# A change to a kernel

A Trainium2 kernel in Tile for eight cores. Each change is traced through the code before it is run; then its result is given, and at the end why.

## The inputs

From the reference program:

~~~python
kernel_name = 'mk_prb_d1_jaxref_r4_74f626'
~~~

The reference program's inputs, by name, type and shape, before any split over the cores:

~~~text
L0_attn_x: bfloat16 [2, 2048, 256]
L0_attn_W_in: bfloat16 [768, 256]
L0_attn_W_out: bfloat16 [256, 256]
L0_ffn_ln_w: bfloat16 [256]
L0_ffn_ln_b: bfloat16 [256]
L0_ffn_router_w: bfloat16 [256, 8]
L0_ffn_gate_w: bfloat16 [8, 256, 512]
L0_ffn_up_w: bfloat16 [8, 256, 512]
L0_ffn_down_w: bfloat16 [8, 512, 256]
L0_ffn_sh_gate: bfloat16 [256, 512]
L0_ffn_sh_up: bfloat16 [256, 512]
L0_ffn_sh_down: bfloat16 [512, 256]
~~~

## The kernel

This version passes the check below.

~~~python
import numpy as np
import ml_dtypes
from concourse import mybir
import concourse.bass as bass
from concourse.libnrt import CoreAddress
from concourse.replica_groups import get_dma_mask_from_physical, logical_to_physical_core_id
BF = mybir.dt.bfloat16
FH = mybir.dt.float16
F32 = mybir.dt.float32
I32 = mybir.dt.int32
U32 = mybir.dt.uint32
AF = mybir.ActivationFunctionType
ALU = mybir.AluOpType
AX = mybir.AxisListType
NT = 4
NE = 8
BS = 64
NOV = 7
NSLOT = (NE + NOV) * BS
R2 = float(np.sqrt(2.0))
def input_shard_spec():
    return {"L0_attn_x": ("core_a", ("core_b", "hbm"), None)}
def _consts():
    j = np.arange(6, dtype=np.float32)
    alpha = (j + 1.0) ** (-1.5)
    tail = np.flip(np.cumsum(np.flip(alpha)))
    b = np.concatenate([np.zeros(1, np.float32), tail[1:].astype(np.float32), np.zeros(5, np.float32)])
    beta = (b / b.sum()).astype(np.float64)[1:6] * np.array([1, 1, 4, 1, 4.0])
    k = np.arange(128)
    ident = np.eye(128)
    strict = (k[:, None] < k[None, :]).astype(np.float64)
    mask = np.ones((128, 256))
    mask[:, :128] = (k[:, None] <= k[None, :])
    sel = np.zeros((128, 4, 65))
    sel[:, 0, [0, 32, 64]] = 1.0 / 256
    sel[:, 1, [0, 32, 64]] = -1.0
    sel[64, 2, 64] = -1.0
    sel[32, 3, 32] = -1.0
    cb = np.concatenate([ident, sel.reshape(128, 260), strict, mask], 1).astype(ml_dtypes.bfloat16)
    rev = np.tile(np.arange(8, 0, -1.0), (128, 1))
    a = np.tile(np.arange(8) * 64.0, (128, 1))
    jthr = np.tile((np.arange(7) + 1) * 64.0, (128, 1))
    jidx = np.tile(np.arange(7) * 1.0, (128, 1))
    one8 = np.ones((128, 8))
    bet = np.tile(np.repeat(beta, 2), (128, 1))
    pcol = k[:, None] + 128.0 * np.arange(8)[None, :]
    bcol = np.zeros((128, 1))
    bcol[:80, 0] = np.repeat(beta, 16)
    betb = np.tile(np.repeat(beta, 16), (128, 1))
    ch = (k[:, None] // 16 == np.arange(8)[None, :]).astype(np.float16)
    neg1 = -np.ones((128, 1))
    cf = np.concatenate([rev, a, jthr, jidx, one8, bet, pcol, bcol, neg1, betb], 1).astype(np.float32)
    msk = np.zeros((8, 128, 8), np.float32)
    for p in range(8):
        for r in range(8):
            if r // 4 == p // 4 and r < p:
                msk[p, :, r] = 1.0
    return cb, ch, cf, msk, beta
def kernel(tc, ins, outs):
    nc = tc.nc
    out = outs[0]
    V, S, G, T = nc.vector, nc.scalar, nc.gpsimd, nc.tensor
    cb_np, ch_np, cf_np, msk_np, beta = _consts()
    cb_d = nc.inline_tensor(cb_np, "cbf")
    ch_d = nc.inline_tensor(ch_np, "cfh")
    cf_d = nc.inline_tensor(cf_np, "cff")
    msk_d = nc.inline_tensor(msk_np, "cmsk")
    groups = [list(range(8))]
    with tc.sbuf_pool(name="sb", bufs=1) as sb, \
         tc.psum_pool(name="pst", bufs=2) as pst, \
         tc.psum_pool(name="psm", bufs=4) as psm, \
         tc.psum_pool(name="psf", bufs=1) as psf, \
         tc.tile_pool(name="dr", bufs=1, space=bass.MemoryType.DRAM) as dr:
        x = sb.tile([128, NT, 256], BF, name="x")
        xin = ins["L0_attn_x"][0].rearrange("(t p) d -> p t d", p=128)
        for h in range(2):
            nc.sync.dma_start(out=x[:, 2 * h:2 * h + 2], in_=xin[:, 2 * h:2 * h + 2])
        ca_ = sb.tile([128, 388], BF, name="ca_")
        nc.scalar.dma_start(out=ca_[:], in_=cb_d[:, 0:388])
        cb = sb.tile([128, 384], BF, name="cb")
        wio = sb.tile([128, 8, 256], BF, name="wio", tag="b4k")
        nc.sync.dma_start(out=wio[:, 0:6], in_=ins["L0_attn_W_in"].rearrange("(c p) d -> p c d", p=128))
        nc.sync.dma_start(out=cb[:], in_=cb_d[:, 388:772])
        rt = sb.tile([128, 2, NE], BF, name="rt")
        lw = sb.tile([128, 2], BF, name="lw")
        lb = sb.tile([128, 2], BF, name="lb")
        nc.sync.dma_start(out=rt[:], in_=ins["L0_ffn_router_w"].rearrange("(k p) e -> p k e", p=128))
        with nc.allow_non_contiguous_dma(reason="two tiny vectors"):
            nc.sync.dma_start(out=lw[:], in_=ins["L0_ffn_ln_w"].rearrange("(k p) -> p k", p=128))
            nc.sync.dma_start(out=lb[:], in_=ins["L0_ffn_ln_b"].rearrange("(k p) -> p k", p=128))
        wbc = sb.tile([128, 256], BF, name="wbc")
        bbc = sb.tile([128, 256], BF, name="bbc")
        nc.sync.dma_start(out=wbc[:], in_=ins["L0_ffn_ln_w"][:].partition_broadcast(128))
        nc.sync.dma_start(out=bbc[:], in_=ins["L0_ffn_ln_b"][:].partition_broadcast(128))
        cf = sb.tile([128, cf_np.shape[1]], F32, name="cf")
        nc.sync.dma_start(out=cf[:], in_=cf_d[:, :])
        ch = sb.tile([128, ch_np.shape[1]], FH, name="ch")
        nc.sync.dma_start(out=ch[:], in_=ch_d[:, :])
        shg = sb.tile([128, 2, 512], BF, name="shg")
        shu = sb.tile([128, 2, 512], BF, name="shu")
        shd = sb.tile([128, 4, 256], BF, name="shd")
        nc.sync.dma_start(out=shg[:], in_=ins["L0_ffn_sh_gate"].rearrange("(k p) f -> p k f", p=128))
        nc.sync.dma_start(out=shu[:], in_=ins["L0_ffn_sh_up"].rearrange("(k p) f -> p k f", p=128))
        nc.sync.dma_start(out=shd[:], in_=ins["L0_ffn_sh_down"].rearrange("(c p) d -> p c d", p=128))
        nc.sync.dma_start(out=wio[:, 6:8], in_=ins["L0_attn_W_out"].rearrange("(c p) d -> p c d", p=128))
        pid = nc.sync.partition_id()
        msk = sb.tile([128, 8], F32, name="msk")
        nc.sync.dma_start(out=msk[:], in_=msk_d[bass.ds(pid, 1)].rearrange("a p r -> (a p) r"))
        W = sb.tile([128, NE, 3072], BF, name="W")
        for e in range(NE):
            nc.sync.dma_start(out=W[:, e, 0:1024].rearrange("p (k f) -> p k f", k=2),
                              in_=ins["L0_ffn_gate_w"][e].rearrange("(k p) f -> p k f", p=128))
            nc.sync.dma_start(out=W[:, e, 1024:2048].rearrange("p (k f) -> p k f", k=2),
                              in_=ins["L0_ffn_up_w"][e].rearrange("(k p) f -> p k f", p=128))
            nc.sync.dma_start(out=W[:, e, 2048:3072].rearrange("p (c d) -> p c d", c=4),
                              in_=ins["L0_ffn_down_w"][e].rearrange("(c p) d -> p c d", p=128))
        ident = ca_[:, 0:128]
        strict = cb[:, 0:128]
        mask = cb[:, 128:384]
        ones = cb[:, 256:384]
        selb = ca_[:, 128:388].rearrange("p (a b) -> p a b", a=4)
        cor = sb.tile([128, 2, 65], FH, name="cor")
        G.tensor_copy(cor[:], selb[:, 2:4])
        identh = sb.tile([128, 128], FH, name="identh")
        identf = sb.tile([128, 128], F32, name="identf")
        iota_ = sb.tile([128, NSLOT], FH, name="iota")
        maskh_ = sb.tile([128, 256], FH, name="maskh")
        iota = iota_[:]
        maskh = maskh_[:]
        onesh = maskh_[:, 128:256]
        o = [0]
        def take(n):
            o[0] += n
            return cf[:, o[0] - n:o[0]]
        rev, cA, jthr, jidx, one8, bet10, pcol, bcol, neg1, betb = [take(n) for n in (8, 8, 7, 7, 8, 10, 8, 1, 1, 80)]
        warm = sb.tile([128, 1], F32, name="warm")
        G.memset(warm[:], 0.0)
        S.activation(warm[:], warm[:], AF.Silu)
        mhalf = sb.tile([128, 2, NT], F32, name="mhalf")
        G.memset(mhalf[:], -0.5)
        Sf = sb.tile([128, NT, 5, 16], F32, name="Sf")
        onesf = sb.tile([128, 1], F32, name="onesf")
        G.memset(onesf[:], 1.0)
        mine = sb.tile([128, 16], F32, name="mine")
        G.memset(mine[:], 0.0)
        F4 = dict(tag="f4", bufs=11)
        wz = sb.tile([128, 512], BF, name="wz", tag="tr")
        V.memset(wz[:], 0.0)
        pf = [psf.tile([128, 2, 256], F32, name=f"pf{i}") for i in range(2)]
        scr = [a[:].rearrange("p a b -> p (a b)") for a in pf]
        def dummy(n):
            for i in range(n):
                T.matmul(scr[1], lhsT=wz[:, 0:128], rhs=wz[:], start=True, stop=True)
        ms = tc.manual_schedule(engines={mybir.EngineType.PE, mybir.EngineType.Pool, mybir.EngineType.DVE, mybir.EngineType.Activation})
        ms.__enter__()
        dummy(6)
        st = sb.tile([128, NT, 6], F32, name="st")
        mv = sb.tile([128, NT, 2], F32, name="mv")
        for t in range(NT):
            V.bn_stats(st[:, t, :], x[:, t, :])
        for t in range(NT):
            V.bn_aggr(mv[:, t, :], st[:, t, :])
        mean = mv[:, :, 0]
        var = mv[:, :, 1]
        v2 = sb.tile([128, 2, NT], F32, name="v2")
        xT = sb.tile([128, 2, 512], BF, name="xT")
        ps = pst.tile([128, 2, 512], BF, name="tp")
        for k in range(2):
            for t in range(NT):
                T.transpose(ps[:, k, t * 128:(t + 1) * 128], x[:, t, k * 128:(k + 1) * 128], ident)
        V.tensor_scalar(v2[:, 0, :], var, 1e-5, None, op0=ALU.add)
        V.tensor_copy(xT[:, 0, :], ps[:, 0, :])
        V.scalar_tensor_tensor(v2[:, 1, :], v2[:, 0, :], 1e-5, var, op0=ALU.mult, op1=ALU.add)
        V.tensor_copy(xT[:, 1, :], ps[:, 1, :])
        rs = sb.tile([128, 2, NT], F32, name="rs")
        G.tensor_tensor(rs[:, 1], v2[:, 1], mhalf[:, 1], op=ALU.pow)
        G.tensor_tensor(rs[:, 0], v2[:, 0], mhalf[:, 0], op=ALU.pow)
        rs4 = sb.tile([128, NT], F32, name="rs4")
        G.tensor_scalar(rs4[:], rs[:, 0], 0.25, None, op0=ALU.mult)
        G.iota(iota, [[1, NSLOT]], base=0, channel_multiplier=0, allow_small_or_imprecise_dtypes=True)
        G.tensor_copy(identf[:], ident)
        G.tensor_copy(identh[:], ident)
        G.tensor_copy(maskh, mask)
        WT = sb.tile([128, 2, 1024], BF, name="WT")
        for k in range(2):
            ps = pst.tile([128, 768], BF, name="tp")
            for c in (2, 3, 4, 5, 0, 1):
                T.transpose(ps[:, c * 128:(c + 1) * 128], wio[:, c, k * 128:(k + 1) * 128], ident)
            if k == 0:
                S.copy(WT[:, k, 0:768], ps[:])
            else:
                V.tensor_copy(WT[:, k, 0:768], ps[:])
        mr = sb.tile([65, 512], FH, name="mr")
        mh = sb.tile([65, 512], FH, name="mh")
        sr = sb.tile([65, 768], FH, name="sr")
        sh_ = sb.tile([65, 768], FH, name="sh_")
        pm = scr[0][0:65, :]
        def rowsum(o_, i, rhs, last):
            for k in range(2):
                T.matmul(o_, lhsT=selb[:, i], rhs=rhs(k), start=(k == 0), stop=(last and k == 1))
        rowsum(pm, 0, lambda k: xT[:, k, :], True)
        pm2_ = psm.tile([128, 512], F32, name="mm")
        pm2 = pm2_[0:65, :]
        rowsum(pm2, 0, lambda k: xT[:, k, :], False)
        S.copy(mh[:], pm)
        HI, LO = 1.0 - 1e-6, -1.0 + 1e-6
        TK = [sb.tile([128, 1024], F32, name=f"TK{p}", **F4) for p in range(5)]
        vv = sb.tile([128, NT, 256], BF, name="vv")
        wr = sb.tile([128, 2, 2, NE], F32, name="wr")
        whl = sb.tile([128, 2, 2, 2, NE], BF, name="whl")
        V.tensor_tensor(wr[:, :, 0], rt[:], lw[:].unsqueeze(2).to_broadcast([128, 2, NE]), op=ALU.mult)
        V.tensor_tensor(wr[:, :, 1], rt[:], lb[:].unsqueeze(2).to_broadcast([128, 2, NE]), op=ALU.mult)
        nf = sb.tile([128, NT, 256], BF, name="nf", tag="nf")
        def z1(t):
            V.tensor_scalar(nf[:, t, :], x[:, t, :], mv[:, t, 0:1], rs[:, 1, t:t + 1], op0=ALU.subtract, op1=ALU.mult)
        V.tensor_copy(whl[:, :, 0], wr[:])
        z1(0)
        V.tensor_tensor(whl[:, :, 1], wr[:], whl[:, :, 0], op=ALU.subtract)
        for t in (1, 2, 3):
            z1(t)
        pkv = []
        def main(t):
            ps = psm.tile([128, 512], F32, name="mm")
            pkv.append(ps)
            for k in range(2):
                T.matmul(ps[:], lhsT=xT[:, k, t * 128:(t + 1) * 128], rhs=WT[:, k, 256:768], start=(k == 0), stop=False)
        def rank3(t):
            ps = pkv[t]
            T.matmul(ps[:], lhsT=mr[:, t * 128:(t + 1) * 128], rhs=sr[:, 256:768], start=False, stop=True)
            S.activation(TK[0][:, t * 256:(t + 1) * 256], ps[:, 0:256], AF.Copy, scale=rs4[:, t:t + 1])
            S.activation(vv[:, t, :], ps[:, 256:512], AF.Copy, scale=rs[:, 0, t:t + 1])
        pw_ = scr[1][0:65, :]
        rowsum(pw_, 1, lambda k: WT[:, k, 256:768], True)
        pr = psm.tile([128, 6, 2, NE], F32, name="mm")
        for t in range(NT):
            for k in range(2):
                T.matmul(pr[:, t], lhsT=xT[:, k, t * 128:(t + 1) * 128], rhs=whl[:, k, :, 0], start=(k == 0), stop=(k == 1))
        for k in range(2):
            T.matmul(pr[:, 4:6], lhsT=ones, rhs=whl[:, k], start=(k == 0), stop=(k == 1))
        S.copy(sh_[:, 256:768], pw_)
        T.matmul(pm2, lhsT=cor[0:65, 0], rhs=mh[:], start=False, stop=True)
        S.copy(mr[:], pm2)
        rowsum(pm, 1, lambda k: WT[:, k, 256:768], False)
        T.matmul(pm, lhsT=cor[0:65, 1], rhs=sh_[:, 256:768], start=False, stop=True)
        S.copy(sr[:, 256:768], pm)
        main(0)
        main(1)
        s1c0 = sb.tile([128, 2, NE], F32, name="s1c0")
        lg = sb.tile([128, NT, NE], F32, name="lg")
        B3 = [128, NT, NE]
        mx = sb.tile([128, NT], F32, name="mx")
        sc = sb.tile([128, NT], F32, name="sc")
        eq = sb.tile([128, NT, NE], F32, name="eq")
        m2 = sb.tile([128, NT], F32, name="m2")
        oh = sb.tile([128, NT, NE], BF, name="oh")
        def nmul(w_, op, a, b):
            V.tensor_tensor(nf[:, a:b], nf[:, a:b], w_[:].unsqueeze(1).to_broadcast([128, b - a, 256]), op=op)
        V.tensor_copy(s1c0[:], pr[:, 4])
        nmul(wbc, ALU.mult, 0, 1)
        V.tensor_tensor(s1c0[:], pr[:, 5], s1c0[:], op=ALU.add)
        nmul(bbc, ALU.add, 0, 1)
        V.tensor_tensor(lg[:], mean.unsqueeze(2).to_broadcast(B3), s1c0[:, 0:1, :].to_broadcast(B3), op=ALU.mult)
        nmul(wbc, ALU.mult, 1, 2)
        V.tensor_tensor(lg[:], pr[:, 0:4, 0, :], lg[:], op=ALU.subtract)
        nmul(bbc, ALU.add, 1, 2)
        V.tensor_tensor(lg[:], pr[:, 0:4, 1, :], lg[:], op=ALU.add)
        nmul(wbc, ALU.mult, 2, 3)
        V.tensor_tensor(lg[:], lg[:], rs[:, 1, :].unsqueeze(2).to_broadcast(B3), op=ALU.mult)
        nmul(bbc, ALU.add, 2, 3)
        V.tensor_tensor(lg[:], lg[:], s1c0[:, 1:2, :].to_broadcast(B3), op=ALU.add)
        nmul(wbc, ALU.mult, 3, 4)
        V.tensor_reduce(mx[:], lg[:], axis=AX.X, op=ALU.max)
        nmul(bbc, ALU.add, 3, 4)
        V.tensor_tensor(eq[:], lg[:], mx[:].unsqueeze(2).to_broadcast(B3), op=ALU.is_equal)
        ra = sb.tile([128, 2, NT], F32, name="ra")
        V.scalar_tensor_tensor(ra[:, 0], mean, -1.0, rs[:, 0], op0=ALU.mult, op1=ALU.mult)
        V.tensor_tensor(eq[:], eq[:], rev.unsqueeze(1).to_broadcast(B3), op=ALU.mult)
        V.tensor_scalar(ra[:, 1], rs[:, 0], 1.0, None, op0=ALU.add)
        V.tensor_reduce(m2[:], eq[:], axis=AX.X, op=ALU.max)
        V.tensor_tensor(oh[:], rev.unsqueeze(1).to_broadcast(B3), m2[:].unsqueeze(2).to_broadcast(B3), op=ALU.is_equal)
        nfT = sb.tile([128, 2, 512], BF, name="nfT")
        rank3(0)
        main(2)
        rank3(1)
        ps = pst.tile([128, 2, 512], BF, name="tp")
        for k in range(2):
            for t in range(NT):
                T.transpose(ps[:, k, t * 128:(t + 1) * 128], nf[:, t, k * 128:(k + 1) * 128], ident)
        V.tensor_copy(nfT[:].rearrange("p k s -> p (k s)"), ps[:].rearrange("p k s -> p (k s)"))
        rank3(2)
        S.activation(sc[:], mx[:], AF.Tanh, scale=0.5)
        V.tensor_scalar(sc[:], sc[:], 0.5, 0.5, op0=ALU.mult, op1=ALU.add)
        main(3)
        rank3(3)
        pk = pst.tile([128, NT + 1, NE], F32, name="tp")
        for t in range(NT):
            T.matmul(pk[:, NT, :], lhsT=ones, rhs=oh[:, t, :], start=(t == 0), stop=(t == NT - 1))
        for t in range(NT):
            for t2 in range(t):
                T.matmul(pk[:, t, :], lhsT=ones, rhs=oh[:, t2, :], start=(t2 == 0), stop=False)
            T.matmul(pk[:, t, :], lhsT=strict, rhs=oh[:, t, :], start=(t == 0), stop=True)
        B7 = [128, NE, NOV]
        B78 = [128, NOV, NE]
        g7 = sb.tile([128, NE, NOV], F32, name="g7")
        g8 = sb.tile([128, NOV, NE], F32, name="g8")
        ob = sb.tile([128, NE], F32, name="ob")
        cum = sb.tile([128, NE], F32, name="cum")
        bv = sb.tile([128, NE], F32, name="bv")
        ab = sb.tile([128, NE], F32, name="ab")
        sl = sb.tile([128, NT, NE], F32, name="sl")
        slf = sb.tile([128, NT], F32, name="slf")
        slh = sb.tile([128, NT], FH, name="slh")
        slb = sb.tile([128, 512], FH, name="slb")
        eb = sb.tile([128, NOV], F32, name="eb")
        ebi = sb.tile([128, NOV], I32, name="ebi")
        ebi2 = sb.tile([128, NOV], I32, name="ebi2")
        V.tensor_scalar(TK[0][:], TK[0][:], HI, LO, op0=ALU.min, op1=ALU.max)
        V.tensor_tensor(g7[:], pk[:, NT, :].unsqueeze(2).to_broadcast(B7), jthr.unsqueeze(1).to_broadcast(B7), op=ALU.is_gt)
        V.tensor_reduce(ob[:], g7[:], axis=AX.X, op=ALU.add)
        V.tensor_tensor_scan(cum[:], one8, ob[:], 0.0, op0=ALU.mult, op1=ALU.add)
        V.tensor_tensor(bv[:], cum[:], ob[:], op=ALU.subtract)
        V.tensor_tensor(g8[:], cum[:].unsqueeze(1).to_broadcast(B78), jidx.unsqueeze(2).to_broadcast(B78), op=ALU.is_le)
        V.tensor_scalar(bv[:], bv[:], 64.0, 448.0, op0=ALU.mult, op1=ALU.add)
        V.tensor_reduce(eb[:], g8[:], axis=AX.X, op=ALU.add)
        V.tensor_tensor(ab[:], cA, bv[:], op=ALU.subtract)
        V.tensor_scalar(ebi[:], eb[:], 7.0, None, op0=ALU.min)
        V.scalar_tensor_tensor(sl[:], pk[:, 0:NT, :], 64.0, ab[:].unsqueeze(1).to_broadcast(B3), op0=ALU.is_lt, op1=ALU.mult)
        V.tensor_tensor(sl[:], pk[:, 0:NT, :], sl[:], op=ALU.add)
        sq = [sb.tile([128, 1024], F32, name=n_, **F4) for n_ in ("sqk", "w4k", "ddk")]
        hs = sb.tile([128, 4, 512], BF, name="hs", **F4)
        sg4 = []
        def shared(c):
            pg = psm.tile([128, 512], F32, name="mm")
            for k in range(2):
                T.matmul(pg[:], lhsT=shg[:, k, c * 128:(c + 1) * 128], rhs=nfT[:, k, :], start=(k == 0), stop=(k == 1))
            pu = psm.tile([128, 512], F32, name="mm")
            for k in range(2):
                T.matmul(pu[:], lhsT=shu[:, k, c * 128:(c + 1) * 128], rhs=nfT[:, k, :], start=(k == 0), stop=(k == 1))
            sg = sb.tile([128, 512], BF, name="sg", tag="sg", bufs=2)
            S.activation(sg[:], pg[:], AF.Silu)
            sg4.append((pu, sg))
        def hsm(c):
            pu, sg = sg4[c]
            V.tensor_tensor(hs[:, c, :], pu[:], sg[:], op=ALU.mult)
        P = sb.tile([128, NT, NSLOT], BF, name="P", tag="P8")
        def perm(t):
            V.tensor_scalar(P[:, t, :], iota, slf[:, t:t + 1], sc[:, t:t + 1], op0=ALU.is_equal, op1=ALU.mult)
        shared(0)
        shared(1)
        S.activation(sq[0][:], TK[0][:], AF.Square, scale=R2)
        hsm(0)
        V.tensor_tensor(sl[:], sl[:], bv[:].unsqueeze(1).to_broadcast(B3), op=ALU.add)
        hsm(1)
        V.tensor_tensor(sl[:], sl[:], oh[:], op=ALU.mult)
        shared(2)
        shared(3)
        V.tensor_scalar(TK[1][:], sq[0][:], -1.0, None, op0=ALU.add)
        V.tensor_reduce(slf[:], sl[:], axis=AX.X, op=ALU.add)
        V.tensor_copy(slh[:], slf[:])
        hsm(2)
        perm(0)
        perm(1)
        hsm(3)
        perm(2)
        perm(3)
        ps = pst.tile([128, 2, 256], BF, name="tp")
        for k in range(2):
            for c in range(2):
                T.transpose(ps[:, k, c * 128:(c + 1) * 128], wio[:, 6 + c, k * 128:(k + 1) * 128], ident)
        S.copy(WT[:, :, 768:1024], ps[:])
        TV = sb.tile([128, 5, NT, 256], BF, name="TV")
        vflat = vv[:].rearrange("p t c -> p (t c)")
        tr = sb.tile([128, 64, 8], F32, name="tr", tag="tr")
        def tv(eng, p):
            eng.tensor_tensor(TV[:, p].rearrange("p t c -> p (t c)"), TK[p][:], vflat, op=ALU.mult)
        def hsumP(p):
            k4 = TK[p][:].rearrange("p (a d) -> p a d", d=16)
            G.tensor_tensor(tr[:], k4[:, :, 0:8], k4[:, :, 8:16], op=ALU.add)
            G.tensor_tensor(tr[:, :, 0:4], tr[:, :, 0:4], tr[:, :, 4:8], op=ALU.add)
            G.tensor_tensor(tr[:, :, 0:2], tr[:, :, 0:2], tr[:, :, 2:4], op=ALU.add)
            t4 = tr[:].rearrange("p (a h) d -> p a h d", h=16)
            G.tensor_tensor(Sf[:, :, p, :], t4[:, :, :, 0], t4[:, :, :, 1], op=ALU.add)
        def hsumV(p):
            V.tensor_reduce(Sf[:, :, p, :], TK[p][:].rearrange("p (a h d) -> p a h d", h=16, d=16), axis=AX.X, op=ALU.add)
        allt = sb.tile([128, 8, 16], F32, name="allt")
        exch = tc.collective(replica_groups=groups, shared_outs=[allt[:]], sems=1)
        cc = exch.__enter__()
        tv(G, 0)
        hsumP(0)
        tv(G, 1)
        hsumP(1)
        def f4(n_, dt=F32):
            return sb.tile([128, 1024], dt, name=n_, **F4)
        TQ = [f4("TQ0"), f4("TQ1"), None, None, None]
        sqq = [f4("sqq"), f4("w4q"), None]
        TQ[2] = f4("TQ2")
        sqq[2] = f4("ddq")
        TQ[3] = f4("TQ3")
        TQ[4] = f4("TQ4")
        TL = [f4(f"TL{p}", FH) for p in range(5)]
        TH = [sb.tile([128, 1024], FH, name=f"TH{p}", tag="th", bufs=5) for p in range(5)]
        pq_ = scr[1][0:65, 0:256]
        rowsum(pq_, 1, lambda k: WT[:, k, 0:256], True)
        pq2 = scr[0][0:65, 0:256]
        rowsum(pq2, 1, lambda k: WT[:, k, 0:256], False)
        S.copy(sh_[:, 0:256], pq_)
        prs = psm.tile([128, 512], F32, name="mm")
        for t in range(NT):
            T.matmul(prs[:, t * 128:(t + 1) * 128], lhsT=rs4[:, t:t + 1].to_broadcast([128, 128]), rhs=identf, start=True, stop=True)
        rbc = sb.tile([128, 512], F32, name="rbc")
        S.copy(rbc[:], prs[:])
        T.matmul(pq2, lhsT=cor[0:65, 1], rhs=sh_[:, 0:256], start=False, stop=True)
        S.copy(sr[:, 0:256], pq2)
        pqs = []
        for h in range(2):
            ps = psm.tile([128, 512], F32, name="mm")
            pqs.append(ps)
            hsl = slice(h * 128, (h + 1) * 128)
            for k in range(2):
                T.matmul(ps[:], lhsT=WT[:, k, hsl], rhs=xT[:, k, :], start=(k == 0), stop=False)
        V.scalar_tensor_tensor(TK[2][:], TK[1][:], -0.5, TK[0][:], op0=ALU.add, op1=ALU.mult)
        for h in range(2):
            hsl = slice(h * 128, (h + 1) * 128)
            T.matmul(pqs[h][:], lhsT=sr[:, hsl], rhs=mr[:], start=False, stop=True)
            V.tensor_tensor(TQ[0][:, h * 512:(h + 1) * 512], pqs[h][:], rbc[:], op=ALU.mult)
        S.activation(sq[1][:], TK[1][:], AF.Square, scale=R2)
        S.activation(TK[3][:], sq[1][:], AF.Identity, bias=neg1, scale=1.0)
        tv(G, 2)
        tv(G, 3)
        V.scalar_tensor_tensor(sq[2][:], sq[1][:], -0.5, TK[1][:], op0=ALU.add, op1=ALU.subtract)
        V.tensor_scalar(TQ[0][:], TQ[0][:], HI, LO, op0=ALU.min, op1=ALU.max)
        V.tensor_tensor(TK[4][:], sq[2][:], TK[0][:], op=ALU.mult)
        tv(V, 4)
        xsT = sb.tile([128, 2, NSLOT], BF, name="xsT")
        for c0, c1 in ((0, 512), (512, NSLOT)):
            for k in range(2):
                ps = psm.tile([128, c1 - c0], F32, name="mm")
                for t in range(NT):
                    T.matmul(ps[:], lhsT=nf[:, t, k * 128:(k + 1) * 128], rhs=P[:, t, c0:c1], start=(t == 0), stop=(t == NT - 1))
                S.copy(xsT[:, k, c0:c1], ps[:])
        psl = pst.tile([128, 512], F32, name="tp")
        for t in range(NT):
            T.matmul(psl[:, t * 128:(t + 1) * 128], lhsT=slh[:, t:t + 1].to_broadcast([128, 128]), rhs=identh[:], start=True, stop=True)
        S.copy(slb[:], psl[:])
        for t in range(NT):
            for c in range(4):
                T.matmul(pf[t // 2][:, t % 2, :], lhsT=hs[:, c, t * 128:(t + 1) * 128], rhs=shd[:, c, :], start=(c == 0 and t % 2 == 0), stop=False)
        def wov(j):
            w_ = sb.tile([128, 3072], BF, name="wov", tag="wov", bufs=3)[:] if j < 3 else W[:, j - 3, :]
            er = nc.sync.value_load((ebi if j < 3 else ebi2)[0:1, j:j + 1], min_val=0, max_val=7)
            nc.sync.dma_start(out=w_[:, 0:1024].rearrange("p (k f) -> p k f", k=2),
                              in_=ins["L0_ffn_gate_w"][bass.ds(er, 1)].rearrange("a (k p) f -> p (a k) f", p=128))
            nc.sync.dma_start(out=w_[:, 1024:2048].rearrange("p (k f) -> p k f", k=2),
                              in_=ins["L0_ffn_up_w"][bass.ds(er, 1)].rearrange("a (k p) f -> p (a k) f", p=128))
            nc.sync.dma_start(out=w_[:, 2048:3072].rearrange("p (c d) -> p c d", c=4),
                              in_=ins["L0_ffn_down_w"][bass.ds(er, 1)].rearrange("a (c p) d -> p (a c) d", p=128))
            return w_
        wo_ = [wov(j) for j in range(3)]
        def wgt(b, o_, n_):
            if b < NE:
                return W[:, b, o_:o_ + n_]
            return wo_[b - NE][:, o_:o_ + n_]
        def gu(i):
            blks = [2 * i, 2 * i + 1] if i < 7 else [14]
            nb = len(blks)
            pg = psm.tile([128, 2, 4, BS], F32, name="mm")
            pu = psm.tile([128, 2, 4, BS], F32, name="mm")
            for pp, off in ((pg, 0), (pu, 1024)):
                for j, b in enumerate(blks):
                    for c in range(4):
                        for k in range(2):
                            T.matmul(pp[:, j, c, :], lhsT=wgt(b, off + k * 512 + c * 128, 128), rhs=xsT[:, k, b * BS:(b + 1) * BS], start=(k == 0), stop=(k == 1))
            sg = sb.tile([128, 2, 4, BS], BF, name="sgr", tag="sg", bufs=2)
            hb = sb.tile([128, 2, 4, BS], BF, name="hb", bufs=2)
            S.activation(sg[:, 0:nb], pg[:, 0:nb], AF.Silu)
            V.tensor_tensor(hb[:, 0:nb], pu[:, 0:nb], sg[:, 0:nb], op=ALU.mult)
            return i, blks, hb
        ysl = []
        PT = sb.tile([128, 8, 512], BF, name="PT", tag="P8")
        def mkpt(*ii):
            for i in ii:
                V.tensor_scalar(PT[:, i, :], slb[:], pcol[:, i:i + 1], None, op0=ALU.is_equal)
        def comb(i, ts=range(NT)):
            n_ = 128 if i < 7 else 64
            for t in ts:
                T.matmul(pf[t // 2][:, t % 2, :], lhsT=PT[0:n_, i, t * 128:(t + 1) * 128], rhs=ysl[i][0:n_, :], start=False, stop=False)
        def down(a):
            i, blks, hb = a
            nb = len(blks)
            py = psm.tile([128, 256], F32, name="mm")
            for c in range(4):
                for j, b in enumerate(blks):
                    T.matmul(py[j * 64:(j + 1) * 64, :], lhsT=hb[:, j, c, :], rhs=wgt(b, 2048 + c * 256, 256), start=(c == 0), stop=(c == 3))
            ys = sb.tile([128, 256], BF, name="ys", bufs=7)
            S.copy(ys[0:64 * nb, :], py[0:64 * nb, :])
            ysl.append(ys)
        base = sb.tile([128, NT, 256], F32, name="base", tag="b4k")
        def bas(t):
            S.activation(base[:, t, :], x[:, t, :], AF.Identity, scale=ra[:, 1, t:t + 1], bias=ra[:, 0, t:t + 1])
        SH = sb.tile([128, NT, 80], FH, name="SH")
        SL = sb.tile([128, NT, 80], FH, name="SL")
        Sb = sb.tile([128, NT, 80], F32, name="Sb", tag="tr")
        carB = sb.tile([128, 16], F32, name="carB")
        tot_ = []
        def tots(c0, t0):
            if not tot_:
                tot_.append(psm.tile([128, 32], F32, name="mm"))
            for p in range(5):
                for h in range(2):
                    j = c0 + p * 2 + h
                    for t in (0, 1):
                        T.matmul(tot_[0][:, j:j + 1], lhsT=TV[:, p, t0 + t, h * 128:(h + 1) * 128], rhs=ones[:, 0:1], start=(t == 0), stop=(t == 1))
        hsumV(2)
        hsumP(3)
        b0 = gu(0)
        hsumV(4)
        bas(0)
        bas(1)
        S.activation(sqq[0][:], TQ[0][:], AF.Square, scale=R2)
        b1 = gu(1)
        tots(0, 0)
        down(b0)
        tots(16, 2)
        S.copy(TH[0][:], TQ[0][:])
        G.tensor_tensor(Sb[:], Sf[:].rearrange("p t a b -> p t (a b)"), betb.unsqueeze(1).to_broadcast([128, NT, 80]), op=ALU.mult)
        G.tensor_copy(SH[:], Sb[:])
        G.tensor_tensor(SL[:], Sb[:], SH[:], op=ALU.subtract)
        b2 = gu(2)
        for t in range(NT):
            T.matmul(tot_[0][0:80, 26:27], lhsT=Sf[:, t].rearrange("p a b -> p (a b)"), rhs=onesf[:], start=(t == 0), stop=(t == NT - 1))
        totA = sb.tile([128, 10], F32, name="totA")
        V.tensor_copy(totA[:], tot_[0][:, 0:10])
        V.tensor_tensor(mine[:, 0:10], tot_[0][:, 16:26], totA[:], op=ALU.add)
        V.tensor_copy(mine[0:80, 10:11], tot_[0][0:80, 26:27])
        V.tensor_tensor(carB[:, 0:10], totA[:], bet10, op=ALU.mult)
        V.tensor_copy(ebi2[:], ebi[:])
        (recv,) = cc.sems
        inc = cc.remote_dma_broadcast_einops(allt[:], mine[:], remote_sem=recv, repeat="R p f -> S p R f")
        cc.wait_inc(recv, inc, acquire=[allt[:]])
        exch.__exit__(None, None, None)
        down(b1)
        wo_ += [wov(j) for j in range(3, 7)]
        bas(2)
        bas(3)
        V.tensor_scalar(TQ[1][:], sqq[0][:], -1.0, None, op0=ALU.add)
        S.activation(sqq[1][:], TQ[1][:], AF.Square, scale=R2)
        V.scalar_tensor_tensor(TQ[2][:], TQ[1][:], -0.5, TQ[0][:], op0=ALU.add, op1=ALU.mult)
        b3 = gu(3)
        S.copy(TH[1][:], TQ[1][:])
        G.tensor_tensor(TL[0][:], TQ[0][:], TH[0][:], op=ALU.subtract)
        G.tensor_tensor(TL[1][:], TQ[1][:], TH[1][:], op=ALU.subtract)
        V.scalar_tensor_tensor(sqq[2][:], sqq[1][:], -0.5, TQ[1][:], op0=ALU.add, op1=ALU.subtract)
        down(b2)
        ksc = sb.tile([128, NT, 80], F32, name="ksc", **F4)
        psk = pst.tile([128, NT, 80], F32, name="tp")
        for s_ in (SH, SL):
            T.matmul(psk[:], lhsT=maskh[:, 0:128], rhs=s_[:], start=(s_ is SH), stop=False)
            for t in range(NT - 1):
                T.matmul(psk[:, t + 1:NT, :], lhsT=onesh, rhs=s_[:, t:t + 1, :].to_broadcast([128, NT - 1 - t, 80]), start=False, stop=False)
        cm = sb.tile([128, 16, 8], F32, name="cm")
        V.tensor_tensor(cm[:], allt[:].rearrange("p r f -> p f r"), msk[:].unsqueeze(1).to_broadcast([128, 16, 8]), op=ALU.mult)
        car = sb.tile([128, 16], F32, name="car")
        V.tensor_reduce(car[:], cm[:], axis=AX.X, op=ALU.add)
        V.tensor_tensor(car[:, 0:10], car[:, 0:10], bet10, op=ALU.mult)
        V.tensor_tensor(carB[:, 0:10], carB[:, 0:10], car[:, 0:10], op=ALU.add)
        V.tensor_tensor(car[:, 10:11], car[:, 10:11], bcol, op=ALU.mult)
        cdh = sb.tile([128, 1], FH, name="cdh")
        cdl = sb.tile([128, 1], FH, name="cdl")
        V.tensor_copy(cdh[:], car[:, 10:11])
        V.tensor_tensor(cdl[:], car[:, 10:11], cdh[:], op=ALU.subtract)
        b4 = gu(4)
        S.copy(TH[2][:], TQ[2][:])
        G.tensor_tensor(TL[2][:], TQ[2][:], TH[2][:], op=ALU.subtract)
        down(b3)
        psq = pst.tile([128, NT, 5, 16], F32, name="tp")
        def qsum(p):
            for t in range(NT):
                for h in range(2):
                    for Tq in (TH, TL):
                        T.matmul(psq[:, t, p, h * 8:h * 8 + 8], lhsT=Tq[p][:, h * 512 + t * 128:h * 512 + t * 128 + 128], rhs=ch[:], start=(Tq is TH), stop=(Tq is TL))
        accs = [None, None]
        pend, pacc = [], []
        def numer(p, hf):
            t0 = 2 * hf
            ca = carB if hf else car
            pc = psm.tile([128, 2, 256], F32, name="mm")
            for h in range(2):
                hsl = slice(h * 128, (h + 1) * 128)
                T.matmul(pc[:, h, :], lhsT=TV[:, p, t0, hsl], rhs=mask[:, 0:256], start=True, stop=False)
                T.matmul(pc[:, h, 128:256], lhsT=TV[:, p, t0 + 1, hsl], rhs=mask[:, 0:128], start=False, stop=True)
            cs = sb.tile([128, 2, 256], BF, name="cs", bufs=3)
            for h in range(2):
                j = p * 2 + h
                S.activation(cs[:, h, :], pc[:, h, :], AF.Identity, bias=ca[:, j:j + 1], scale=float(beta[p]))
            pend.append((p, hf, cs))
            if len(pend) > 1:
                flush()
        def addup():
            while pacc:
                hf, pr_ = pacc.pop(0)
                V.tensor_tensor(accs[hf][:], accs[hf][:], pr_[:], op=ALU.add)
        def flush():
            p, hf, cs = pend.pop(0)
            pr_ = sb.tile([128, 2, 256], BF, name="prod", bufs=6)
            (G if hf and p < 3 else V).tensor_tensor(pr_[:], TH[p][:].rearrange("p (h s) -> p h s", h=2)[:, :, hf * 256:hf * 256 + 256], cs[:], op=ALU.mult)
            addup()
            if p == 0:
                accs[hf] = pr_
            else:
                pacc.append((hf, pr_))
        def prb(hf):
            pb = pst.tile([128, 2, 256], F32, name="tp")
            for h in range(2):
                for t in range(2):
                    T.matmul(pb[:, h, t * 128:(t + 1) * 128], lhsT=rdx[:, 2 * hf + t, h * 8:(h + 1) * 8, :].rearrange("p a b -> p (a b)"), rhs=ident, start=True, stop=True)
            return pb
        def norm(hf, pb):
            oT = sb.tile([128, 2, 256], BF, name="oT", bufs=2)
            V.tensor_tensor(oT[:], accs[hf][:], pb[:], op=ALU.mult)
            return oT
        def proj(hf, oT, dst):
            for t in range(2):
                for h in range(2):
                    T.matmul(pf[hf][:, t, :], lhsT=oT[:, h, t * 128:(t + 1) * 128], rhs=WT[:, h, 768:1024], start=False, stop=(h == 1 and t == 1))
            for t in range(2):
                V.tensor_tensor(dst[:, 2 * hf + t, :], pf[hf][:, t, :], base[:, 2 * hf + t, :], op=ALU.add)
        numer(0, 0)
        S.activation(TQ[3][:], sqq[1][:], AF.Identity, bias=neg1, scale=1.0)
        V.tensor_tensor(TQ[4][:], sqq[2][:], TQ[0][:], op=ALU.mult)
        V.tensor_copy(TH[3][:], TQ[3][:])
        G.tensor_tensor(TL[3][:], TQ[3][:], TH[3][:], op=ALU.subtract)
        b5 = gu(5)
        numer(1, 0)
        down(b4)
        V.tensor_copy(TH[4][:], TQ[4][:])
        G.tensor_tensor(TL[4][:], TQ[4][:], TH[4][:], op=ALU.subtract)
        for c_ in (cdh, cdl):
            T.matmul(psk[:], lhsT=c_[0:80, :].to_broadcast([80, 128]), rhs=identh[0:80, 0:80].unsqueeze(1).to_broadcast([80, NT, 80]), start=False, stop=(c_ is cdl))
        S.copy(ksc[:], psk[:])
        numer(2, 0)
        mkpt(0, 1)
        qsum(0)
        numer(3, 0)
        down(b5)
        qsum(1)
        numer(4, 0)
        mkpt(2, 3)
        qsum(2)
        b6 = gu(6)
        numer(0, 1)
        qsum(3)
        qsum(4)
        dpr = sb.tile([128, NT, 5, 16], F32, name="dpr", **F4)
        rd = sb.tile([128, NT, 16], F32, name="rd")
        V.tensor_tensor(dpr[:], psq[:], ksc[:].rearrange("p t (a b) -> p t a b", a=5), op=ALU.mult)
        V.tensor_reduce(rd[:], dpr[:].rearrange("p t a b -> p t b a"), axis=AX.X, op=ALU.add)
        V.tensor_scalar(rd[:], rd[:], 1e-7, None, op0=ALU.add)
        V.reciprocal(rd[:], rd[:])
        rdx = sb.tile([128, NT, 16, 16], BF, name="rdx", **F4)
        V.tensor_copy(rdx[:], rd[:].unsqueeze(3).to_broadcast([128, NT, 16, 16]))
        numer(1, 1)
        down(b6)
        comb(0)
        comb(1)
        b7 = gu(7)
        numer(2, 1)
        mkpt(4, 5, 6, 7)
        comb(2)
        comb(3)
        down(b7)
        numer(3, 1)
        pbA = prb(0)
        oTA = norm(0, pbA)
        pbB = prb(1)
        rdB = sb.tile([128, 2, 256], BF, name="rdB", tag="rbc")
        fin = sb.tile([128, NT, 256], BF, name="fin", tag="nf")
        numer(4, 1)
        S.copy(rdB[:], pbB[:])
        for i in range(4, 8):
            comb(i, (0, 1))
        flush()
        addup()
        proj(0, oTA, fin)
        for i in range(4, 8):
            comb(i, (2, 3))
        oTB = norm(1, rdB)
        proj(1, oTB, fin)
        every = [sb.tile([128, 8, 256], BF, name=f"every{t}", **F4) for t in range(NT)]
        ov = out.rearrange("b s d -> (b s) d").rearrange("(r t p) d -> t p r d", r=8, p=128)
        with tc.collective(replica_groups=groups, shared_outs=[e_[:] for e_ in every], sems=NT) as cc:
            for arm in tc.SwitchCoreId([mybir.EngineType.Pool, mybir.EngineType.SP], n=128):
                rank = arm.logical % 8
                phys = [logical_to_physical_core_id(arm.logical - rank + r, arm.node_id_4) for r in range(8)]
                masks = [get_dma_mask_from_physical(phys[r], phys[0]) for r in range(8)]
                root = CoreAddress.from_physical(phys[0])
                if rank == 0:
                    cc.wait_entry_barrier(synchronizes=[])
                for t in range(NT):
                    if rank == 0:
                        cc.wait_inc(cc.sems[t], sum(m.bit_count() for m in masks[1:]), acquire=[every[t][:]])
                        nc.sync.dma_start(out=ov[t][:, 0], in_=fin[:, t])
                        nc.sync.dma_start(out=ov[t][:, 1:8], in_=every[t][:, 1:8])
                    else:
                        cc.remote_dma(every[t][:, rank], fin[:, t], remote_sem=cc.sems[t], pid=root.pnc, routing_id=root.rid,
                                      dma_engine_mask=masks[rank])
        ms.__exit__(None, None, None)
~~~

## The check

Each version is built for the chip and then run in the instruction-level simulator with its race detector on. The run must end, and the outputs must be finite and agree with the reference within bounds. A version can fail by a data race, a semaphore race, a deadlock, NaN or inf, wrong values, a read of memory that it has not written, or a refusal by the build. The simulator fills memory that was never written with NaN and refuses most reads of bytes that still belong to an earlier tile. Tile gives a tile its slot at its first write; tiles of one tag take their slots in the order in which the code first writes them, while other ready work may be reordered; a deadlock over slots is found when the kernel is built.

## Change 1, to the kernel above

~~~diff
--- before.py
+++ after.py
@@ -43,13 +43,12 @@
     jidx = np.tile(np.arange(7) * 1.0, (128, 1))
     one8 = np.ones((128, 8))
     bet = np.tile(np.repeat(beta, 2), (128, 1))
-    pcol = k[:, None] + 128.0 * np.arange(8)[None, :]
     bcol = np.zeros((128, 1))
     bcol[:80, 0] = np.repeat(beta, 16)
     betb = np.tile(np.repeat(beta, 16), (128, 1))
     ch = (k[:, None] // 16 == np.arange(8)[None, :]).astype(np.float16)
     neg1 = -np.ones((128, 1))
-    cf = np.concatenate([rev, a, jthr, jidx, one8, bet, pcol, bcol, neg1, betb], 1).astype(np.float32)
+    cf = np.concatenate([rev, a, jthr, jidx, one8, bet, bcol, neg1, betb], 1).astype(np.float32)
     msk = np.zeros((8, 128, 8), np.float32)
     for p in range(8):
         for r in range(8):
@@ -132,7 +131,7 @@
         def take(n):
             o[0] += n
             return cf[:, o[0] - n:o[0]]
-        rev, cA, jthr, jidx, one8, bet10, pcol, bcol, neg1, betb = [take(n) for n in (8, 8, 7, 7, 8, 10, 8, 1, 1, 80)]
+        rev, cA, jthr, jidx, one8, bet10, bcol, neg1, betb = [take(n) for n in (8, 8, 7, 7, 8, 10, 1, 1, 80)]
         warm = sb.tile([128, 1], F32, name="warm")
         G.memset(warm[:], 0.0)
         S.activation(warm[:], warm[:], AF.Silu)
@@ -309,8 +308,7 @@
         ab = sb.tile([128, NE], F32, name="ab")
         sl = sb.tile([128, NT, NE], F32, name="sl")
         slf = sb.tile([128, NT], F32, name="slf")
-        slh = sb.tile([128, NT], FH, name="slh")
-        slb = sb.tile([128, 512], FH, name="slb")
+        slu = sb.tile([128, NT], U32, name="slu")
         eb = sb.tile([128, NOV], F32, name="eb")
         ebi = sb.tile([128, NOV], I32, name="ebi")
         ebi2 = sb.tile([128, NOV], I32, name="ebi2")
@@ -356,7 +354,7 @@
         shared(3)
         V.tensor_scalar(TK[1][:], sq[0][:], -1.0, None, op0=ALU.add)
         V.tensor_reduce(slf[:], sl[:], axis=AX.X, op=ALU.add)
-        V.tensor_copy(slh[:], slf[:])
+        V.tensor_copy(slu[:], slf[:])
         hsm(2)
         perm(0)
         perm(1)
@@ -438,10 +436,6 @@
                 for t in range(NT):
                     T.matmul(ps[:], lhsT=nf[:, t, k * 128:(k + 1) * 128], rhs=P[:, t, c0:c1], start=(t == 0), stop=(t == NT - 1))
                 S.copy(xsT[:, k, c0:c1], ps[:])
-        psl = pst.tile([128, 512], F32, name="tp")
-        for t in range(NT):
-            T.matmul(psl[:, t * 128:(t + 1) * 128], lhsT=slh[:, t:t + 1].to_broadcast([128, 128]), rhs=identh[:], start=True, stop=True)
-        S.copy(slb[:], psl[:])
         for t in range(NT):
             for c in range(4):
                 T.matmul(pf[t // 2][:, t % 2, :], lhsT=hs[:, c, t * 128:(t + 1) * 128], rhs=shd[:, c, :], start=(c == 0 and t % 2 == 0), stop=False)
@@ -476,14 +470,11 @@
             V.tensor_tensor(hb[:, 0:nb], pu[:, 0:nb], sg[:, 0:nb], op=ALU.mult)
             return i, blks, hb
         ysl = []
-        PT = sb.tile([128, 8, 512], BF, name="PT", tag="P8")
-        def mkpt(*ii):
-            for i in ii:
-                V.tensor_scalar(PT[:, i, :], slb[:], pcol[:, i:i + 1], None, op0=ALU.is_equal)
-        def comb(i, ts=range(NT)):
-            n_ = 128 if i < 7 else 64
-            for t in ts:
-                T.matmul(pf[t // 2][:, t % 2, :], lhsT=PT[0:n_, i, t * 128:(t + 1) * 128], rhs=ysl[i][0:n_, :], start=False, stop=False)
+        y_d = dr.tile([NSLOT, 256], BF, name="y_d")
+        def store():
+            while ysl:
+                i, nb, ys = ysl.pop(0)
+                nc.sync.dma_start(out=y_d[128 * i:128 * i + 64 * nb, :], in_=ys[0:64 * nb, :])
         def down(a):
             i, blks, hb = a
             nb = len(blks)
@@ -493,7 +484,9 @@
                     T.matmul(py[j * 64:(j + 1) * 64, :], lhsT=hb[:, j, c, :], rhs=wgt(b, 2048 + c * 256, 256), start=(c == 0), stop=(c == 3))
             ys = sb.tile([128, 256], BF, name="ys", bufs=7)
             S.copy(ys[0:64 * nb, :], py[0:64 * nb, :])
-            ysl.append(ys)
+            ysl.append((i, nb, ys))
+            if len(ysl) > 2:
+                store()
         base = sb.tile([128, NT, 256], F32, name="base", tag="b4k")
         def bas(t):
             S.activation(base[:, t, :], x[:, t, :], AF.Identity, scale=ra[:, 1, t:t + 1], bias=ra[:, 0, t:t + 1])
@@ -595,19 +588,26 @@
             pend.append((p, hf, cs))
             if len(pend) > 1:
                 flush()
+        bprod = []
         def addup():
             while pacc:
-                hf, pr_ = pacc.pop(0)
-                V.tensor_tensor(accs[hf][:], accs[hf][:], pr_[:], op=ALU.add)
+                V.tensor_tensor(accs[0][:], accs[0][:], pacc.pop(0)[:], op=ALU.add)
+        def accB(a, b):
+            if a == 0:
+                accs[1] = psm.tile([128, 2, 256], F32, name="mm")
+            for p in range(a, b):
+                T.matmul(accs[1][:], lhsT=ident, rhs=bprod[p][:], start=(p == 0), stop=(p == 4))
         def flush():
             p, hf, cs = pend.pop(0)
             pr_ = sb.tile([128, 2, 256], BF, name="prod", bufs=6)
             (G if hf and p < 3 else V).tensor_tensor(pr_[:], TH[p][:].rearrange("p (h s) -> p h s", h=2)[:, :, hf * 256:hf * 256 + 256], cs[:], op=ALU.mult)
             addup()
-            if p == 0:
-                accs[hf] = pr_
+            if hf:
+                bprod.append(pr_)
+            elif p == 0:
+                accs[0] = pr_
             else:
-                pacc.append((hf, pr_))
+                pacc.append(pr_)
         def prb(hf):
             pb = pst.tile([128, 2, 256], F32, name="tp")
             for h in range(2):
@@ -621,7 +621,9 @@
         def proj(hf, oT, dst):
             for t in range(2):
                 for h in range(2):
-                    T.matmul(pf[hf][:, t, :], lhsT=oT[:, h, t * 128:(t + 1) * 128], rhs=WT[:, h, 768:1024], start=False, stop=(h == 1 and t == 1))
+                    T.matmul(pf[hf][:, t, :], lhsT=oT[:, h, t * 128:(t + 1) * 128], rhs=WT[:, h, 768:1024], start=False, stop=False)
+            for t in range(2):
+                T.matmul(pf[hf][:, t, :], lhsT=ident, rhs=yg[:, 2 * hf + t, :], start=False, stop=(t == 1))
             for t in range(2):
                 V.tensor_tensor(dst[:, 2 * hf + t, :], pf[hf][:, t, :], base[:, 2 * hf + t, :], op=ALU.add)
         numer(0, 0)
@@ -632,23 +634,25 @@
         b5 = gu(5)
         numer(1, 0)
         down(b4)
-        V.tensor_copy(TH[4][:], TQ[4][:])
+        S.copy(TH[4][:], TQ[4][:])
         G.tensor_tensor(TL[4][:], TQ[4][:], TH[4][:], op=ALU.subtract)
         for c_ in (cdh, cdl):
             T.matmul(psk[:], lhsT=c_[0:80, :].to_broadcast([80, 128]), rhs=identh[0:80, 0:80].unsqueeze(1).to_broadcast([80, NT, 80]), start=False, stop=(c_ is cdl))
         S.copy(ksc[:], psk[:])
         numer(2, 0)
-        mkpt(0, 1)
         qsum(0)
         numer(3, 0)
         down(b5)
         qsum(1)
         numer(4, 0)
-        mkpt(2, 3)
         qsum(2)
         b6 = gu(6)
         numer(0, 1)
+        b7 = gu(7)
+        down(b6)
         qsum(3)
+        numer(1, 1)
+        down(b7)
         qsum(4)
         dpr = sb.tile([128, NT, 5, 16], F32, name="dpr", **F4)
         rd = sb.tile([128, NT, 16], F32, name="rd")
@@ -658,32 +662,23 @@
         V.reciprocal(rd[:], rd[:])
         rdx = sb.tile([128, NT, 16, 16], BF, name="rdx", **F4)
         V.tensor_copy(rdx[:], rd[:].unsqueeze(3).to_broadcast([128, NT, 16, 16]))
-        numer(1, 1)
-        down(b6)
-        comb(0)
-        comb(1)
-        b7 = gu(7)
         numer(2, 1)
-        mkpt(4, 5, 6, 7)
-        comb(2)
-        comb(3)
-        down(b7)
         numer(3, 1)
+        yg = sb.tile([128, NT, 256], BF, name="yg", tag="rbc")
+        for t in range(NT):
+            G.indirect_dma_start(out=yg[:, t, :], out_offset=None, in_=y_d[:, :],
+                                 in_offset=bass.IndirectOffsetOnAxis(ap=slu[:, t:t + 1], axis=0))
+        numer(4, 1)
         pbA = prb(0)
         oTA = norm(0, pbA)
         pbB = prb(1)
-        rdB = sb.tile([128, 2, 256], BF, name="rdB", tag="rbc")
+        rdB = sb.tile([128, 2, 256], BF, name="rdB")
         fin = sb.tile([128, NT, 256], BF, name="fin", tag="nf")
-        numer(4, 1)
         S.copy(rdB[:], pbB[:])
-        for i in range(4, 8):
-            comb(i, (0, 1))
         flush()
-        addup()
+        accB(0, 5)
+        oTB = norm(1, rdB)
         proj(0, oTA, fin)
-        for i in range(4, 8):
-            comb(i, (2, 3))
-        oTB = norm(1, rdB)
         proj(1, oTB, fin)
         every = [sb.tile([128, 8, 256], BF, name=f"every{t}", **F4) for t in range(NT)]
         ov = out.rearrange("b s d -> (b s) d").rearrange("(r t p) d -> t p r d", r=8, p=128)
~~~

### Trace

1. The diff in order.
 - `_consts` and `take`: `pcol` (8 columns) leaves both the concatenation and the name list.
 - `slh`/`slb` go; `slu` [128,4] U32 replaces them, written by `V.tensor_copy(slu[:], slf[:])`.
 - The `psl` tile (tag "tp") with its matmuls and copy goes.
 - `PT` (tag "P8"), `mkpt` and `comb` go; DRAM tile `y_d` [960,256] BF and `store()` arrive.
 - `down` appends `(i, nb, ys)` and calls `store()` under a length test.
 - `accB` and `bprod`: the second half is summed on PE into a "mm" PSUM tile.
 - `proj` adds an identity matmul of `yg`.
 - `TH[4]` is copied by S rather than V.
 - `gu(7)`, `down(b6)`, `down(b7)` and `numer(1,1)` move earlier; four indirect gathers fill `yg` (tag "rbc"); `rdB` gets its own tag; the tail is reordered.

2. Constants. The new concatenation has widths 8, 8, 7, 7, 8, 10, 1, 1, 80, in the order rev, a, jthr, jidx, one8, bet, bcol, neg1, betb. `take` uses the same widths and names. The only readers of `pcol` were in `mkpt`, which is gone. Consistent.

3. Who writes `slu`? The copy follows `V.tensor_reduce(slf...)` on Vector. Slots are integers 0 to 959, exact in fp32 and in the conversion. The gather reads `slu[:, t:t+1]`, one index per partition, on GpSimd; the Trainium skill assigns indirect DMA to that engine. Each index picks a 512-byte row and `yg[:, t, :]` is 512 bytes per partition, so shapes agree.

4. Does `accB` see five products? `numer` flushes once more than one entry is pending. `numer(0,1)` flushes (4, half 0), which enters `pacc`. `numer(1,1)` flushes (0, half 1): `addup` drains that entry, then `bprod` gets p=0. `numer(2,1)`, `(3,1)`, `(4,1)` append p=1, 2, 3, and the last `flush()` appends p=4. `accs[0]` is complete before `norm(0, pbA)`. `accB(0,5)` runs start at p=0 and stop at p=4 over 512 fp32 columns, one bank.

5. Can "prod" (6 slots) block? Ten tiles are made. `accs[0]` lives until `norm(0)`; half-0 products 1 to 4 are dead once added, the last at `numer(1,1)`. By `numer(4,1)` the live ones are `accs[0]` and half-1 p=0..3, five in all. The p=4 product comes after `norm(0)`. A slot is free each time.

6. PSUM tags. "mm" has four slots: `gu(6)` takes two, `numer(0,1)` one, `gu(7)` two more; the last needs `pg` of b6 released by its Silu, which precedes it on ACT and needs nothing later. For "tp", `psk` is released by the `ksc` copy and `psq` by `dpr`; `pbA` and `pbB` follow those. No cycle. `norm(1, rdB)` reads one PSUM input (`accs[1]`) and one SBUF input, which Vector may do.

7. `proj`: the only start flags in `pf` are the shared expert's, at `t % 2 == 0`. The later matmuls accumulate, the last with stop at t=1, and Vector reads after that. `ident` and `yg` are bf16. Fine.

8. "rbc": the `rbc` tile is 512 × 4 = 2048 bytes and `yg` is 4 × 256 × 2 = 2048 bytes. The last reads of `rbc` are the `TQ[0]` products, long before the gather. `rdB` adds 1024 bytes while `slb` frees 1024. `TH[4]` on S is read by Pool and by `qsum(4)`; Tile orders both.

9. Who writes each row of `y_d` before the gather? The writer is `nc.sync.dma_start(out=y_d[128 * i:128 * i + 64 * nb, :], ...)` inside `store()`, whose only call is under `if len(ysl) > 2:` in `down`. Counting by hand:
 - `down(b0)`: length 1. `down(b1)`: 2. `down(b2)`: 3, so `store()` writes i = 0, 1, 2, rows 0 to 383, and empties the list.
 - `down(b3)`: 1. `down(b4)`: 2. `down(b5)`: 3, so i = 3, 4, 5 are written, rows 384 to 767.
 - `down(b6)`: 1. `down(b7)`: 2. The test 2 > 2 is false.
 No call to `store()` follows `down(b7)`; after it come `qsum(4)`, `dpr`, the remaining `numer` calls and the gathers. Rows 768 to 959 (blocks 12, 13, 14) are never written.

10. Does anything read those rows? The gather's source is `y_d[:, :]`, all 960 rows, and the rows taken are the slots. Blocks 12 to 14 are overflow blocks 4 to 6. Overflow per expert is the count of thresholds 64, 128, ... below its token count, that is ceil(n/64) − 1 for n > 0. With 512 tokens over eight experts the mean load is 64, so about four overflow blocks are usual; a fifth puts tokens in slot 768 or above. For example, five experts with 65 to 128 tokens and three at 64 or below need five blocks. Each of the eight cores routes its own 512 tokens, so at least one core reaching five blocks is likely, though the printed lines do not fix the routing.

11. Could Tile's ordering cover this? It makes the gather wait for the two groups of stores, but there is no write of rows 768 to 959 to wait for. The DRAM tile is fresh, so the bytes are the simulator's NaN fill. If the read is let through, NaN goes from `yg` through the identity matmul into `pf`, `fin` and the output.

12. Weighing. Slots, PSUM, shapes, engines and accumulation flags close. The fault is the missing last flush of `ysl`: two blocks' results never reach `y_d`, yet the gather covers them. It is met at the gather, before any output exists, so a read of memory never written is the likely first report, with NaN in the output as the second form. A pass would need every core to use at most four overflow blocks and a checker that looks only at the rows actually indexed.

Verdict before the run: it reads memory that it has not written, or goes out of bounds (chance of passing: 7 in 100).

### Result

The version produced NaN or inf.

~~~text
concourse.bass_interp.WorkerFailure: Worker process crashed during simulation: 1 (exit code 1), 2 (exit code 1), 3 (exit code 1), 4 (exit code 1), 8 (exit code 1)
Worker 1 raised bass_rust.NonfiniteError: y_d_603 has 4608 nan elements, 14.0625% of the runs that the gather moves
(The other workers' errors are in this exception's `raised`, and on stderr.)
~~~

## Trying a fix

Step 9 found it. Worker 1's `y_d_603` is `y_d`; 4608 NaN elements are 18 rows of 256, and 18/128 is 14.0625% of one gather. The remainder needs a final `store()` after `down(b7)`, before the gathers; the threshold can stay.

~~~diff
--- before.py
+++ after.py
@@ -654,4 +654,5 @@
         numer(1, 1)
         down(b7)
+        store()
         qsum(4)
         dpr = sb.tile([128, NT, 5, 16], F32, name="dpr", **F4)
~~~

The added call stores i = 6 and 7, rows 768 to 959, so all 960 rows are written ahead of the gathers and Tile can order the reads after them. It allocates no tile, and the seven `ys` slots suffice because the earlier stores release theirs. What remains is a fault after the gather that the NaN hid, in the reordered tail or the PSUM sum of `accB`; the trace found none there. Chance of passing: 89 in 100.

The patched version passed the check.

The pass confirms that the undrained tail was the fault, and it shows no second fault behind it. The patch cures this. It gives up no part of the change and keeps the threshold and its batches of three. A last `store()` inside `down` at `i == 7` would be another place, which no run tested. The patched version was not run on a chip.

## Why change 1 failed

The rule comes from the code: every row that a gather can index needs a write, and Tile cannot order a write that is never issued. Before the change `comb` read each `ysl[i]` straight from SBUF, for i = 0 to 7, so no length threshold stood between `down` and the sum.

On a chip (not run) the failing version does harm: those tokens' expert results sit in `ys`, never reach `y_d`, and `proj` adds whatever DRAM held.

The trace in hindsight. Step 9 decided it, by finding the final test 2 > 2 false; step 10 tied the missing rows to slots. Two sentences of the trace are false, though neither touches the verdict's ground. Step 12 says that two blocks' results never reach `y_d`; it is two `ys` tiles, i = 6 and 7, but three blocks, 12 to 14, as step 9 has it. Step 7 says that the only start flags in `pf` are the shared expert's; `dummy` and `rowsum` also start groups there through `scr`, which is a view of `pf`, but all of them come earlier in the code, so its conclusion holds.

Step 12 and the verdict expected the report to name a read of memory never written; the place was right, but the gather reported it as NaN.

The result settles two doubts. Step 10's load estimate was a guess, since the routing is not printed; worker 1 did have tokens in the missing rows, and the four other crashed workers likely did too. Step 11 left open whether the read would be let through: the gather itself is refused, so the path through `pf` and `fin` was never reached. The pass of the patched version bears out the steps that found the slots, PSUM tags and accumulation flags in order, as far as the check reaches.

To carry over. When results are batched in a list and flushed on a length threshold, run the counter to the last item and confirm that whatever then remains in the list is flushed before the consumer, here a gather whose indices can reach every row.
